# A change to a kernel

A Trainium2 kernel in raw Bass. Each change is traced through the code before it is run; then its result is given, and at the end why.

## The inputs

From the reference program:

~~~python
kernel_name = 'mk_xattn_seq_d1_seqx_r2_51e4e8'
~~~

The reference program's inputs, by name, type and shape:

~~~text
x: float32 [4, 2048, 640]
ctx_768: float32 [4, 154, 384]
L0_xattn_Wq: float32 [640, 640]
L0_xattn_Wk: float32 [384, 640]
L0_xattn_Wv: float32 [384, 640]
L0_xattn_Wq_ca: float32 [4, 640]
L0_xattn_Wk_ca: float32 [384, 640]
L0_xattn_Wv_ca: float32 [384, 640]
L0_xattn_Wout: float32 [640, 640]
L0_xattn_b_out: float32 [640]
~~~

## The kernel

This version passes the check below. Parts that the changes do not touch are left out, as marked.

~~~python
from contextlib import ExitStack
import numpy as np
import concourse.bass as bass
from concourse import mybir
F32 = mybir.dt.float32
F32R = mybir.dt.float32r
ACT = mybir.ActivationFunctionType
ALU = mybir.AluOpType
AX_X = mybir.AxisListType.X
B, S, HID = 4, 2048, 640
HEADS, DH = 8, 80
CAD, TOK, CTX = 384, 4, 154
KEYS = CTX - TOK
SCALE = float(DH) ** -0.5
P = 128
KT = HID // P
CT = CAD // P
CHUNK = 512
CHUNKS = S // CHUNK
ST = CHUNK // P
NST = S // P
VW = DH + 1
REM = KEYS - P
GRP = 4
HT = HEADS * TOK
HALF = HID // 2
BH = B * HT
ROW_OF = np.linspace(0, CAD - 1, S).astype(np.int64)
WIN0 = [int(ROW_OF[CHUNK * i]) for i in range(CHUNKS)]
WIN = max(int(ROW_OF[CHUNK * i + CHUNK - 1]) - WIN0[i] + 1 for i in range(CHUNKS))
TILE_HEADS = [[h for h in range(HEADS) if h * DH < (j + 1) * P and (h + 1) * DH > j * P] for j in range(KT)]
PAIRS = [(j, h) for j in range(KT) for h in TILE_HEADS[j]]
PAIR_AT = {jh: n for n, jh in enumerate(PAIRS)}
BANK_HEADS = [[0, 1, 2], [3, 4, 5], [6, 7]]
def score_runs():
    runs = []
    for bank, heads in enumerate(BANK_HEADS):
        for j in range(KT):
            own = [h for h in TILE_HEADS[j] if h in heads]
            if own:
                runs.append((bank, j, own[0], len(own)))
    return runs
RUNS = score_runs()
SLOTS = S // P
def turns():
    order = [("x", 0, kt) for kt in range(KT)] + [("q", 0, j) for j in range(KT)] + [("gather", 0)]
    for s in range(SLOTS):
        c, t = divmod(s, ST)
        ahead = c + 1 < CHUNKS
        if t == ST - 1 and ahead:
            order += [("q", c + 1, j) for j in range(KT)]
        order += [("p", s, part) for part in range(3)]
        if ahead:
            order += [("x", c + 1, kt) for kt in X_TURNS[t]]
        if t == 0 and c:
            order.append(("gather", c))
        order += [("o", s, 0), ("o", s, 1)]
    used, copied, use, bank = [0, 0], [0, 0], {}, 1
    for name in order:
        bank = name[2] if name[0] == "o" else 1 - bank
        use[name] = (bank, used[bank], copied[bank])
        used[bank] += 1
        copied[bank] += name[0] != "o"
    return use, used, copied
X_TURNS = [[], [0, 1], [2, 3, 4], []]
T_USE, T_USED, T_COPIED = turns()
T_HIGH = {}
for _use in T_USE:
    if _use[0] in "xq":
        T_HIGH[_use] = len(T_HIGH)
T_HIGHS = len(T_HIGH)
START = 1
G_ORDER = [("x", 0, 0), ("x", 1, 1), ("x", 2, 0), ("x", 3, 1), ("x", 4, 0)]
G_USE, G_TOTAL = {}, [0, 0]
for _name, _n, _bank in G_ORDER:
    G_USE[(_name, _n, _bank)] = G_TOTAL[_bank]
    G_TOTAL[_bank] += 1
def constants():
# ... lines 79 to 95 left out
    spread = np.tile(np.eye(TOK, dtype=np.float32), (1, 3 * HEADS))
    return {"spread": spread, "ident": ident, "head_of": head_of, "block_of": block_of, "pick": pick, "rem_of": rem_of,
            "last_row": last_row, "hi_lo": hi_lo}
class Steps:
    def __init__(self, eng, sem, rounds, per_round):
        self.eng, self.sem, self.base, self.per_round, self.n = eng, sem, rounds * per_round, per_round, 0
    def done(self, instruction):
        instruction.then_inc(self.sem, 1)
        self.n += 1
        self.eng.wait_ge(self.sem, self.base + self.n)
    def close(self):
        assert self.n == self.per_round, (self.n, self.per_round)
def cross_attention(nc, x, ctx, Wq, Wk, Wv, Wq_ca, Wk_ca, Wv_ca, Wout, b_out,
                    c_ident, c_head_of, c_block_of, c_pick, c_rem_of, c_last_row, c_hi_lo, c_spread, out):
    with ExitStack() as stack:
        def sb(name, shape, dt=F32):
            return stack.enter_context(nc.sbuf_tensor(name, shape, dt))
        def sem(name):
            return stack.enter_context(nc.semaphore(name))
# ... lines 115 to 122 left out
        wo_h, wo_l = sb("wo_h", [P, KT, HID], F32R), sb("wo_l", [P, KT, HID], F32R)
        wg_h, wg_l = sb("wg_h", [P, KT, 3 * HT], F32R), sb("wg_l", [P, KT, 3 * HT], F32R)
        m2 = sb("m2", [VW, HEADS, B, HT + 1])
        vw2_b = sb("vw2_b", [3 * HT + 2, HID], F32R)
        vw2_all = nc.dram_tensor("vw2_all", (3 * HT + 2, B, HID), F32, kind="Internal").ap()
        xc = sb("xc", [P, 2 * ST, HID])
        xt_h, xt_l = sb("xt_h", [P, KT, CHUNK], F32R), sb("xt_l", [P, KT, CHUNK], F32R)
# ... lines 130 to 138 left out
        ctx_in = hsu
        enc_t = sb("enc_t", [P, CT, KEYS])
        unit_max = sb("unit_max", [P, 2, 2 * CT])
        row_max = sb("row_max", [P, 2, CT])
        z_rec = sb("z_rec", [WIN, CHUNKS])
        z_norm = sb("z_norm", [WIN, CHUNKS, HT])
        s2 = sb("s2", [WIN, CHUNKS, HT])
        s2_max = sb("s2_max", [WIN, CHUNKS * HEADS])
        p2 = sb("p2", [WIN, CHUNKS, HT])
        p2_rep = sb("p2_rep", [WIN, CHUNKS, 3, HT])
        p2_chunk = sb("p2_chunk", [WIN, 3 * HT])
        pick = sb("pick", [WIN, CHUNK])
        p2_rows = sb("p2_rows", [3 * HT + 2, CHUNK], F32R)
        keys_h, keys_l = sb("keys_h", [P, len(PAIRS), KEYS], F32R), sb("keys_l", [P, len(PAIRS), KEYS], F32R)
        v_main = sb("v_main", [P, HEADS, VW])
        v_rem = sb("v_rem", [GRP * REM, 2, GRP, VW])
        v_tail = sb("v_tail", [REM, HID])
        qt_h, qt_l = sb("qt_h", [P, KT, CHUNK], F32R), sb("qt_l", [P, KT, CHUNK], F32R)
        g = qt_l[0:3 * HT + 1, 0:CHUNKS, :].rearrange("p j s -> p (j s)")
        o_norm = sb("o_norm", [P, HID])
        probs = sb("probs", [P, HEADS, KEYS])
        probs_rem = sb("probs_rem", [P, HEADS, REM])
        probs_t = sb("probs_t", [P, HEADS + 2, P])
        neg_max = sb("neg_max", [P, 2, HEADS])
        o_rec = sb("o_rec", [P, HEADS])
        ot_h, ot_l = sb("ot_h", [P, HID], F32R), sb("ot_l", [P, HID], F32R)
        o_tile = sb("o_tile", [P, 2, HID])
        stage_w = xc[:, 0:KT, :]
        wq_t = [xc[:, KT + j, :] for j in range(3)] + [o_norm[:, :], probs_t[:, 5:10, :].rearrange("p a b -> p (a b)")]
        v2_bd = cawork[:, 0:KT * B * 3 * HT].rearrange("p (j b n) -> p j b n", j=KT, b=B)
        vw2 = xt_h[:, :, :].rearrange("p j s -> p (j s)").rearrange("p (b n) -> p b n", b=B)
        k2_bd = probs_t[:, 0:KT, :]
        wqca_in, bias_in, ca_rows = o_tile[0:TOK, 0, :], o_tile[3 * HT:3 * HT + 2, 0, :], o_tile[0:B * TOK, 1, 0:CAD]
        bias_tmp = o_tile[3 * HT:3 * HT + 2, 1, :]
        small_t = sb("small_t", [P, CT * B * TOK + KT * TOK])
        ca_t = small_t[:, 0:CT * B * TOK].rearrange("p (k n) -> p k n", k=CT)
        wqca_t = small_t[:, CT * B * TOK:].rearrange("p (k n) -> p k n", k=KT)
        kv2_t = sb("kv2_t", [P, 2, KT, B * TOK])
        wg_full = probs[:, 0:2, :].rearrange("p a b -> p (a b)")[:, 0:KT * HT].rearrange("p (k n) -> p k n", k=KT)
        ps_t = stack.enter_context(nc.psum_tensor("ps_t", [P, 2, 512], F32))
        ps_s = stack.enter_context(nc.psum_tensor("ps_s", [P, 3, 512], F32))
        ps_w = stack.enter_context(nc.psum_tensor("ps_w", [P, 3, 512], F32))
        ps_t_flat = ps_t[:, :, :].rearrange("p a b -> p (a b)")
        ps_s_flat = ps_s[:, :, :].rearrange("p a b -> p (a b)")
        ps_w_flat = ps_w[:, :, :].rearrange("p a b -> p (a b)")
        su_in, su_wout_in, su_pe, su_dve = sem("su_in"), sem("su_wout_in"), sem("su_pe"), sem("su_dve")
        dve_setup, dve_batch, dve_head, dve_p2, dve_tile = (
            sem("dve_setup"), sem("dve_batch"), sem("dve_head"), sem("dve_p2"), sem("dve_tile"))
        kv_in, enc_full, enc_ready, kv_full, keys_ready, vals_ready, v_rem_in = (
            sem("kv_in"), sem("enc_full"), sem("enc_ready"), sem("kv_full"), sem("keys_ready"),
            sem("vals_ready"), sem("v_rem_in"))
# ... lines 190 to 205 left out
        s_full, nmax_ready, p_ready, rem_ready = sem("s_full"), sem("nmax_ready"), sem("p_ready"), sem("rem_ready")
        ov_full, on_ready, ot_high, ot_low, y_full, ya_ready, y_ready = (
            sem("ov_full"), sem("on_ready"), sem("ot_high"), sem("ot_low"), sem("y_full"),
            sem("ya_ready"), sem("y_ready"))
# ... lines 210 to 213 left out
        SETUP_LOADS = 17
        KV_LOADS = 5
        block = stack.enter_context(nc.Block())
        def bank_of(use):
            return T_USE[use][0]
        def filled(b, use):
            return b * T_USED[T_USE[use][0]] + T_USE[use][1] + 1
        def before(b, use):
            return START + b * T_COPIED[T_USE[use][0]] + T_USE[use][2]
        def copied(b, use):
            return before(b, use) + 1
        def g_turn(n, use):
            return n * G_TOTAL[use[2]] + G_USE[use]
        @block.sync
        def _(sp):
# ... lines 229 to 240 left out
            for b in range(B):
                sp.dma_start(o_tile[b * TOK:(b + 1) * TOK, 1, 0:CAD], ctx[b, KEYS:CTX, :]).then_inc(su_in, 16)
            sp.wait_ge(su_dve, 2)
            sp.dma_start(stage_w, Wout.rearrange("(k p) n -> p k n", p=P)).then_inc(su_wout_in, 16)
# ... lines 245 to 247 left out
            with sp.Fori(0, B) as b:
# ... lines 249 to 256 left out
                def load_x(i, k):
                    sp.dma_start(xc[:, k * ST:(k + 1) * ST, :],
                                 x_rows[bass.ds(b * CHUNKS + i, 1)].rearrange("a p t n -> p (a t) n")).then_inc(xc_in[k], 16)
                def load_head(h, k):
                    sp.dma_start(xh[:, k, :, 0:DH],
                                 x_heads[bass.ds(b, 1), :, :, bass.ds(h * DH, DH)].rearrange("a p s d -> p (a s) d")).then_inc(xh_in[k], 16)
                sp.wait_ge(y_ready, START + b * NST)
                load_x(0, 0)
                load_x(1, 1)
                sp.dma_start(vw2_b[:, :].bitcast(F32), vw2_all[:, bass.ds(b, 1), :].rearrange("p a n -> p (a n)")).then_inc(vw2_in, 16)
                for i in range(2, CHUNKS):
                    sp.wait_ge(gt_full[0], (b * CHUNKS + i - 1) * G_TOTAL[0])
# ... lines 269 to 283 left out
                for c in range(CHUNKS):
                    if c:
                        sp.wait_ge(t_full[bank_of(("gather", c - 1))], filled(b, ("gather", c - 1)))
                    sp.dma_start(pick[:, :], c_pick[c]).then_inc(pick_in, 16)
                    if 1 <= c < CHUNKS - 1:
# ... lines 289 to 291 left out
        def _(pe):
            def mm(out, lhs, rhs, start, stop):
                return nc.tensor.matmul(out, lhs, rhs, start=start, stop=stop, skip_group_check=True)
            def mm3(out, lhs_h, lhs_l, rhs_h, rhs_l, start, stop):
                mm(out, lhs_h, rhs_h, start, False)
                mm(out, lhs_h, rhs_l, False, False)
                return mm(out, lhs_l, rhs_h, False, stop)
            def turned(out, in_):
                k = in_.shape[0]
                return nc.tensor.transpose(out, in_, ident[0:k, 0:k])
            pe.wait_ge(su_in, 16 * SETUP_LOADS)
            def turn_wq(dst, j):
                for k in range(KT):
                    last = turned(dst[:, k * P:(k + 1) * P], stage_w[:, k, j * P:(j + 1) * P])
                return last
# ... lines 307 to 341 left out
            def turn_x(k, kt, bank, full):
                for t in range(ST):
                    last = turned(ps_t[:, bank, t * P:(t + 1) * P], xc[:, k * ST + t, kt * P:(kt + 1) * P])
                last.then_inc(full[bank], 1)
            with pe.Fori(0, B) as b:
# ... lines 347 to 365 left out
                with pe.Fori(0, CHUNKS // 2) as ip:
                    for k in range(2):
# ... lines 368 to 370 left out
                        def turn_for_g(use):
                            pe.wait_ge(gt_free[use[2]], START + g_turn(n, use))
                            turn_x(k, use[1], use[2], gt_full)
                        turn_for_g(G_ORDER[0])
                        turn_for_g(G_ORDER[1])
                        for kt in range(KT):
# ... lines 377 to 380 left out
                            last = mm3(ps_w[0:3 * HT, 0, :], wg_h[:, kt, :], wg_l[:, kt, :], xt_h[:, kt, :],
                                       xt_l[:, kt, :], kt == 0, kt == KT - 1)
                            last.then_inc(gx_used if kt < KT - 1 else g_full, 1)
                            if kt + 2 < KT:
                                turn_for_g(G_ORDER[kt + 2])
                def max_unit(h, k, u):
                    c, half = u // 2, u % 2
                    if not (isinstance(h, int) and h == 0 and u < 2):
                        pe.wait_ge(max_free, (b * HEADS + h) * 2 * CT + u - 1)
                    dst = ps_t if half else ps_s
                    for m in range(2):
                        s0 = (half * 2 + m) * 512
                        last = mm(dst[:, m, :], ca_head[0:3 * HT, k, c * P:(c + 1) * P], g[0:3 * HT, s0:s0 + 512], True, True)
                    last.then_inc(max_full, 1)
                def turn_max(h, k):
                    pe.wait_ge(rmax_ready, b * HEADS + h + 1)
                    pe.wait_ge(z_free, START + b * HEADS + (h - 1 if not isinstance(h, int) or h else 0))
                    for c in range(CT):
                        last = nc.tensor.transpose(ps_w[0:1, 2, c * P:(c + 1) * P], row_max[:, k, c:c + 1], ident[:, :])
                    last.then_inc(rmax_t, 1)
                def weights_sum(h, k):
                    pe.wait_ge(hsu_ready, START + b * HEADS + h + 1)
                    pe.wait_ge(z_free, START + b * HEADS + h)
                    for w in range(CHUNKS):
                        last = mm(ps_w[0:WIN, 2, w * (HT + 1):(w + 1) * (HT + 1)], hsu[0:VW, k, WIN0[w]:WIN0[w] + WIN],
                                  m2[:, h, b, :] if isinstance(h, int) and isinstance(b, int) else
                                  m2[:, bass.ds(h, 1), bass.ds(b, 1), :].rearrange("p a c n -> p (a c n)"), True, True)
                    last.then_inc(z_full, 1)
                def scores(h, k, st):
                    mm(ps_w[:, st % 2, 0:CAD], g[:, st * P:(st + 1) * P], ca_head[:, k, :], True, True).then_inc(sc_full, 1)
                def head(h, k, first, last_one):
                    hh = b * HEADS + h
                    pe.wait_ge(head_ready, hh + 1)
                    scores(h, k, 0)
                    scores(h, k, 1)
                    pe.wait_ge(xh_in[k], 16 * (b * (HEADS // 2) + (h // 2 if isinstance(h, int) else hp) + 1))
                    for st in range(NST):
                        pe.wait_ge(w_ready, hh * NST + st + 1)
                        if st == 0:
                            pe.wait_ge(hsu_ready, START + hh)
                        mm(ps_s[0:VW, 2, 0:CAD], xh[:, k, st, :], caw[:, st % 4, :], st == 0, st == NST - 1).then_inc(w_used, 1)
                        if st + 2 < NST:
                            scores(h, k, st + 2)
# ... lines 424 to 449 left out
                tile0, chunk0 = b * SLOTS, b * CHUNKS
                def turn_for_q(c, kts):
                    if 0 in kts:
                        pe.wait_ge(xc_in[c % 2], 16 * (b * CHUNKS + 2 + c // 2 + 1))
                    for kt in kts:
                        use = ("x", c, kt)
                        pe.wait_ge(t_free[bank_of(use)], before(b, use))
                        turn_x(c % 2, kt, bank_of(use), t_full)
                def queries(c):
                    if c:
                        pe.wait_ge(ot_low, tile0 + c * ST - 1)
                    for j in range(KT):
                        use = ("q", c, j)
                        if j == 0:
                            pe.wait_ge(t_free[bank_of(use)], before(b, use))
                            pe.wait_ge(t_free[1 - bank_of(use)], before(b, ("q", c, 1)))
                        elif j > 1:
                            pe.wait_ge(t_free[bank_of(use)], before(b, use))
                        cols = slice(j * P, (j + 1) * P)
                        for kt in range(KT):
                            last = mm3(ps_t[:, bank_of(use), :], wq_h[:, kt, cols], wq_l[:, kt, cols], xt_h[:, kt, :],
                                       xt_l[:, kt, :], kt == 0, kt == KT - 1)
                        last.then_inc(t_full[bank_of(use)], 1)
                def gather(c):
                    use = ("gather", c)
                    pe.wait_ge(pick_in, 16 * (chunk0 + c + 1))
                    pe.wait_ge(p2c_ready, chunk0 + c + 1)
                    pe.wait_ge(t_free[bank_of(use)], before(b, use))
                    mm(ps_t[0:3 * HT, bank_of(use), :], p2_chunk[:, :], pick[:, :], True, True).then_inc(t_full[bank_of(use)], 1)
                def tile_scores(s):
                    c, t = divmod(s, ST)
                    if s:
                        pe.wait_ge(p_ready, tile0 + s)
                    seen = None
                    for bank, j, h0, hs in RUNS:
                        if t == 0:
                            pe.wait_ge(t_free[bank_of(("q", c, j))], copied(b, ("q", c, j)))
                        c0 = (h0 - BANK_HEADS[bank][0]) * KEYS
                        at = PAIR_AT[(j, h0)]
                        rows = slice(t * P, (t + 1) * P)
                        last = mm3(ps_s[:, bank, c0:c0 + hs * KEYS], qt_h[:, j, rows], qt_l[:, j, rows],
                                   keys_h[:, at:at + hs, :].rearrange("p h k -> p (h k)"),
                                   keys_l[:, at:at + hs, :].rearrange("p h k -> p (h k)"), bank != seen, True)
                        seen = bank
                    last.then_inc(s_full, 1)
                def turn_weights(s):
                    if s:
                        pe.wait_ge(ot_low, tile0 + s)
                    pe.wait_ge(p_ready, tile0 + s + 1)
                    pe.wait_ge(rem_ready, tile0 + s + 1)
                    for part in range(3):
                        use = ("p", s, part)
                        bank = bank_of(use)
                        pe.wait_ge(t_free[bank], before(b, use))
                        if part < 2:
                            for q in range(GRP):
                                last = turned(ps_t[:, bank, q * P:(q + 1) * P], probs[:, GRP * part + q, 0:P])
                        else:
                            for r in range(2):
                                last = turned(ps_t[0:GRP * REM, bank, r * P:(r + 1) * P],
                                              probs_rem[:, GRP * r:GRP * (r + 1), :].rearrange("p q k -> p (q k)"))
                        last.then_inc(t_full[bank], 1)
                def values(s):
                    banks = (2, 0)
                    for r in range(2):
                        use = ("p", s, r)
                        pe.wait_ge(t_free[bank_of(use)], copied(b, use))
                        if r == 1:
                            pe.wait_ge(ya_ready, START + tile0 + s)
                        for q in range(GRP):
                            h = GRP * r + q
                            mm(ps_w[:, banks[r], q * VW:(q + 1) * VW], probs_t[:, h, :], v_main[:, h, :], q == 0, False)
                    use = ("p", s, 2)
                    pe.wait_ge(t_free[bank_of(use)], copied(b, use))
                    for r in range(2):
                        mm(ps_w[:, banks[r], 0:GRP * VW], probs_t[0:GRP * REM, HEADS + r, :],
                           v_rem[:, r, :, :].rearrange("p q v -> p (q v)"), False, True).then_inc(ov_full, 1)
                def turn_o(s):
                    pe.wait_ge(on_ready, tile0 + s + 1)
                    for bank in range(2):
                        pe.wait_ge(t_free[bank], before(b, ("o", s, bank)))
                    for j in range(KT):
                        last = turned(ps_t_flat[:, j * P:(j + 1) * P], o_norm[:, j * P:(j + 1) * P])
                        if j in (3, 4):
                            last.then_inc(t_full[j - 3], 1)
                def project(s, half):
                    c, t = divmod(s, ST)
                    if half == 0:
                        pe.wait_ge(ot_low, tile0 + s + 1)
                        if t == 0:
                            pe.wait_ge(t_free[bank_of(("gather", c))], copied(b, ("gather", c)))
                    else:
                        pe.wait_ge(y_ready, START + tile0 + s)
                    cols = slice(half * HALF, (half + 1) * HALF)
                    for kt in range(KT):
                        rows = slice(kt * P, (kt + 1) * P)
                        mm3(ps_w[:, half, 0:HALF], ot_h[:, rows], ot_l[:, rows], wo_h[:, kt, cols],
                            wo_l[:, kt, cols], kt == 0, False)
                    mm(ps_w[:, half, 0:HALF], p2_rows[:, t * P:(t + 1) * P], vw2_b[:, cols], False, True).then_inc(y_full, 1)
                turn_for_q(0, range(KT))
                queries(0)
                gather(0)
                tile_scores(0)
                pe.wait_ge(vw2_in, 16 * (b + 1))
                for s in range(SLOTS):
                    c, t = divmod(s, ST)
                    if s + 1 < SLOTS:
                        if t == ST - 1:
                            queries(c + 1)
                        tile_scores(s + 1)
                    turn_weights(s)
                    if s:
                        project(s - 1, 0)
                    if c + 1 < CHUNKS:
                        turn_for_q(c + 1, X_TURNS[t])
                    values(s)
                    if s:
                        project(s - 1, 1)
                    if t == 0 and c:
                        gather(c)
                    turn_o(s)
                project(SLOTS - 1, 0)
                project(SLOTS - 1, 1)
        @block.scalar
        def _(act):
            copy, exp = ACT.Copy, ACT.Exp
            act.wait_ge(su_dve, 6)
            act.wait_ge(vw2_out, 16)
            with act.Fori(0, B) as b:
                act.wait_ge(enc_full, b + 1)
                nc.scalar.activation(enc_t[:, :, :].rearrange("p c k -> p (c k)"), ps_t[:, 0, 0:CT * KEYS], copy).then_inc(enc_ready, 1)
                act.wait_ge(kv_full, b + 1)
                for half in range(2):
                    nc.scalar.activation(v_main[:, half * GRP:(half + 1) * GRP, 0:DH],
# ... lines 584 to 587 left out
                with act.Fori(0, CHUNKS // 2) as ip:
                    for k in range(2):
                        n = b * CHUNKS + ip * 2 + k
                        for use in G_ORDER:
# ... lines 592 to 595 left out
                            else:
                                act.wait_ge(g_full, START + n)
                            nc.scalar.activation(xt_h[:, kt, :], ps_t[:, bank, :], copy).then_inc(gx_high, 1)
                def head(h, k):
                    hh = b * HEADS + h
                    for st in range(NST):
                        act.wait_ge(sc_full, START + hh * NST + st + 1)
                        act.wait_ge(w_used, hh * NST + st + 1)
                        nc.scalar.activation(caw[:, st % 4, :], ps_w[:, st % 2, 0:CAD], exp, scale=SCALE).then_inc(w_ready, 1)
                    act.wait_ge(w_used, (hh + 1) * NST + 4)
                    nc.scalar.activation(hsu[0:VW, k, :], ps_s[0:VW, 2, 0:CAD], copy).then_inc(hsu_ready, 1)
                with act.Fori(0, HEADS // 2) as hp:
                    head(hp * 2, 0)
# ... lines 609 to 612 left out
                def high(dst, use):
                    act.wait_ge(t_full[bank_of(use)], filled(b, use))
                    nc.scalar.activation(dst, ps_t[:, bank_of(use), :], copy).then_inc(t_high, 1)
                def turned_weights(dst, src, use):
                    act.wait_ge(t_full[bank_of(use)], filled(b, use))
                    nc.scalar.activation(dst, src, copy).then_inc(t_free[bank_of(use)], 1)
                def weights(s):
                    act.wait_ge(nmax_ready, tile0 + s + 1)
                    for h in range(HEADS):
                        bank, c = h // 3, h % 3
                        last = nc.scalar.activation(probs[:, h, :], ps_s[:, bank, c * KEYS:(c + 1) * KEYS], exp,
                                                    bias=neg_max[:, s % 2, h:h + 1], scale=SCALE)
                    last.then_inc(p_ready, 1)
                def store(s):
                    act.wait_ge(y_ready, START + tile0 + s + 1)
                    act.dma_start(out_rows[bass.ds(tile0 + s, 1)].rearrange("a p n -> p (a n)"),
                                  o_tile[:, s % 2, :]).then_inc(stored[s % 2], 16)
# ... lines 630 to 634 left out
                for s in range(SLOTS):
                    c, t = divmod(s, ST)
                    if t == ST - 1 and c + 1 < CHUNKS:
                        for j in range(KT):
                            high(qt_h[:, j, :], ("q", c + 1, j))
                    use = ("p", s, 0)
                    turned_weights(probs_t[:, 0:GRP, :], ps_t[:, bank_of(use), :].rearrange("p (r s) -> p r s", r=GRP), use)
                    use = ("p", s, 2)
                    turned_weights(probs_t[0:GRP * REM, HEADS:HEADS + 2, :],
                                   ps_t[0:GRP * REM, bank_of(use), 0:2 * P].rearrange("p (r s) -> p r s", r=2), use)
                    if s + 1 < SLOTS:
                        weights(s + 1)
                    if s > 1:
                        store(s - 2)
                    if c + 1 < CHUNKS:
                        for kt in X_TURNS[t]:
                            high(xt_h[:, kt, :], ("x", c + 1, kt))
                    for bank in range(2):
                        act.wait_ge(t_full[bank], filled(b, ("o", s, bank)))
                    nc.scalar.activation(ot_h[:, :], ps_t_flat[:, 0:HID], copy).then_inc(ot_high, 1)
                store(SLOTS - 2)
                store(SLOTS - 1)
            for k in range(2):
                act.wait_ge(stored[k], START + 16 * B * SLOTS // 2)
        @block.vector
        def _(dve):
            v = nc.vector
            dve.wait_ge(su_in, 16 * SETUP_LOADS)
            steps = Steps(dve, dve_setup, 0, 0)
            for started in (s2_ready, y_ready, ya_ready, z_free, hsu_ready, g_ready, g_full, sc_full, *gt_free, *t_free, *stored):
                dve.sem_inc(started, START)
            dve.sem_inc(gx_used, KT - 1)
            dve.sem_inc(w_used, 4)
            v.memset(p2_rows[3 * HT:3 * HT + 2, :].bitcast(F32), 1.0)
            v.memset(v_main[:, :, DH:VW], 1.0)
            v.memset(m2[:, :, :, :], 0.0)
            steps.done(v.memset(v_rem[:, :, :, :], 0.0))
            v.tensor_copy(m2[:, :, :, HT:HT + 1], last_row[:, :].unsqueeze(1).unsqueeze(1).broadcast_to([VW, HEADS, B, 1]))
            for r in range(2):
                v.tensor_copy(v_rem[:, r, :, DH], rem_of[:, :])
            steps.done(v.tensor_copy(wq_h[:, :, :], stage_w))
            v.tensor_tensor(wq_l[:, :, :], stage_w, wq_h[:, :, :], ALU.subtract)
            dve.wait_ge(su_pe, 1)
            for j, src in enumerate((ps_t_flat, ps_s_flat, ps_w_flat)):
                v.tensor_copy(wq_t[j], src[:, 0:HID])
            n = CT * B * TOK + KT * TOK
            steps.done(v.tensor_copy(small_t[:, :], ps_s[:, 2, 0:n]))
            wg_src = wqca_t.unsqueeze(2).broadcast_to([P, KT, HEADS, TOK])
            wg_mask = head_of[:, :, :].unsqueeze(3).broadcast_to([P, KT, HEADS, TOK])
            steps.done(v.tensor_tensor(wg_full.rearrange("p k (h t) -> p k h t", h=HEADS), wg_src, wg_mask, ALU.mult))
            for r in range(3):
                last = v.tensor_copy(wg_h[:, :, r * HT:(r + 1) * HT], wg_full)
            steps.done(last)
            for r in range(3):
                last = v.tensor_tensor(wg_l[:, :, r * HT:(r + 1) * HT], wg_full, wg_h[:, :, 0:HT], ALU.subtract)
            last.then_inc(su_dve, 1)
            dve.wait_ge(su_pe, 2)
            v.tensor_copy(wq_t[3], ps_t_flat[:, 0:HID])
            v.tensor_copy(wq_t[4], ps_s_flat[:, 0:HID])
# ... lines 694 to 728 left out
            last.then_inc(su_dve, 1)
            def low_x(b, n, k, order, turn, high, free):
                for use in order[0:KT]:
                    _, kt, bank = use
                    dve.wait_ge(high, n * KT + kt + 1)
                    v.tensor_tensor(xt_l[:, kt, :], ps_t[:, bank, :], xt_h[:, kt, :], ALU.subtract).then_inc(free[bank], 1)
            with dve.Fori(0, B) as b:
                dve.wait_ge(kv_full, b + 1)
# ... lines 737 to 747 left out
                low = slice(HT, 2 * HT)
                v.tensor_tensor(ca_all[low, :], ps_w[low, 2, 0:CAD], ca_all[low, :], ALU.subtract).then_inc(keys_ready, 1)
                with dve.Fori(0, CHUNKS // 2) as ip:
                    for k in range(2):
# ... lines 752 to 755 left out
                        at = bass.ds(i * CHUNK, CHUNK)
                        v.tensor_copy(g[0:3 * HT, at], ps_w[0:3 * HT, 0, :]).then_inc(g_high, 1)
                        dve.wait_ge(g_high, n + 1)
                        low = slice(2 * HT, 3 * HT)
                        v.tensor_tensor(g[low, at], ps_w[low, 0, :], g[low, at], ALU.subtract).then_inc(g_ready, 1)
                def set_head(h, k):
                    v.tensor_scalar(ca_head[0:3 * HT, k, :], ca_all[:, :],
                                    block_of[:, bass.ds(h, 1)] if not isinstance(h, int) else block_of[:, h:h + 1],
                                    None, ALU.mult).then_inc(head_set, 1)
                def maxima(h, k):
                    first = (b * HEADS + h) * 2 * CT
                    for u in range(2 * CT):
                        dve.wait_ge(max_full, first + u + 1)
                        src = ps_t if u % 2 else ps_s
                        v.tensor_reduce(unit_max[:, k, u:u + 1], src[:, 0:2, :], mybir.AxisListType.XY, ALU.max).then_inc(max_free, 1)
                    dve.wait_ge(max_free, first + 2 * CT)
                    v.tensor_reduce(row_max[:, k, :], unit_max[:, k, :].rearrange("p (c a) -> p c a", a=2), AX_X, ALU.max).then_inc(rmax_ready, 1)
                    dve.wait_ge(rmax_t, b * HEADS + h + 1)
                    v.tensor_scalar(ca_head[3 * HT:3 * HT + 1, k, :], ps_w[0:1, 2, 0:CAD], -1.0, None, ALU.mult).then_inc(head_ready, 1)
                def add_head(h):
                    hh = b * HEADS + h
# ... lines 777 to 787 left out
                def head(h, k, first):
                    dve.wait_ge(sc_full, START + (b * HEADS + h) * NST)
                    set_head(h + 1, 1 - k)
                    if not first:
                        add_head(h - 1)
                    maxima(h + 1, 1 - k)
# ... lines 794 to 807 left out
                steps.done(v.tensor_reduce(s2_max[:, :], by_head(s2), AX_X, ALU.max))
                v.tensor_tensor(by_head(s2), by_head(s2), spread_t, ALU.subtract).then_inc(s2_ready, 1)
                dve.wait_ge(e2_ready, b + 1)
                steps.done(v.tensor_reduce(s2_max[:, :], by_head(p2), AX_X, ALU.add))
# ... lines 812 to 816 left out
                steps.close()
                tile0 = b * SLOTS
                steps = Steps(dve, dve_tile, b, CHUNKS + 3 * SLOTS)
                dve.wait_ge(p2_ready, b + 1)
                def low(dst, high_part, use):
                    dve.wait_ge(t_high, b * T_HIGHS + T_HIGH[use] + 1)
                    v.tensor_tensor(dst, ps_t[:, bank_of(use), :], high_part, ALU.subtract).then_inc(t_free[bank_of(use)], 1)
                def pick_window(c):
                    v.tensor_copy(p2_chunk[:, :], p2_rep[:, c, :, :].rearrange("p r n -> p (r n)")).then_inc(p2c_ready, 1)
                def picked(c):
                    use = ("gather", c)
                    dve.wait_ge(t_full[bank_of(use)], filled(b, use))
                    steps.done(v.tensor_copy(p2_rows[0:3 * HT, :], ps_t[0:3 * HT, bank_of(use), :]))
                    low_rows = slice(2 * HT, 3 * HT)
                    v.tensor_tensor(p2_rows[low_rows, :], ps_t[low_rows, bank_of(use), :], p2_rows[low_rows, :],
                                    ALU.subtract).then_inc(t_free[bank_of(use)], 1)
                def maximum(s):
                    dve.wait_ge(s_full, tile0 + s + 1)
                    v.tensor_reduce(neg_max[:, s % 2, 0:6].rearrange("p (a h) -> p a h", a=2),
                                    ps_s[:, 0:2, 0:3 * KEYS].rearrange("p a (h k) -> p a h k", h=3), AX_X, ALU.max)
                    steps.done(v.tensor_reduce(neg_max[:, s % 2, 6:8], ps_s[:, 2, 0:2 * KEYS].rearrange("p (h k) -> p h k", h=2),
                                               AX_X, ALU.max))
                    v.tensor_scalar(neg_max[:, s % 2, :], neg_max[:, s % 2, :], -SCALE, None, ALU.mult).then_inc(nmax_ready, 1)
                def remaining(s):
                    dve.wait_ge(p_ready, tile0 + s + 1)
                    v.tensor_copy(probs_rem[:, :, :], probs[:, :, P:KEYS]).then_inc(rem_ready, 1)
                def turned_weights(s):
                    use = ("p", s, 1)
                    dve.wait_ge(t_full[bank_of(use)], filled(b, use))
                    v.tensor_copy(probs_t[:, GRP:HEADS, :],
                                  ps_t[:, bank_of(use), :].rearrange("p (r s) -> p r s", r=GRP)).then_inc(t_free[bank_of(use)], 1)
                def normalise(s):
                    for r in range(2):
                        dve.wait_ge(ov_full, (tile0 + s) * 2 + r + 1)
                        o = ps_w[:, 2 if r == 0 else 0, 0:GRP * VW].rearrange("p (q v) -> p q v", q=GRP)
                        steps.done(v.reciprocal(o_rec[:, r * GRP:(r + 1) * GRP], o[:, :, DH]))
                        last = v.tensor_tensor(o_norm[:, r * HALF:(r + 1) * HALF].rearrange("p (q d) -> p q d", q=GRP),
                                               o[:, :, 0:DH],
                                               o_rec[:, r * GRP:(r + 1) * GRP].unsqueeze(2).broadcast_to([P, GRP, DH]), ALU.mult)
                    last.then_inc(on_ready, 1)
                def add_rows(s, half):
                    c, t = divmod(s, ST)
                    if half == 0:
                        dve.wait_ge(stored[s % 2], START + 16 * (b * (SLOTS // 2) + s // 2))
                    dve.wait_ge(y_full, (tile0 + s) * 2 + half + 1)
                    cols = slice(half * HALF, (half + 1) * HALF)
                    v.tensor_tensor(o_tile[:, s % 2, cols], ps_w[:, half, 0:HALF], xc[:, c % 2 * ST + t, cols],
                                    ALU.add).then_inc((ya_ready, y_ready)[half], 1)
                pick_window(0)
                for kt in range(KT):
# ... lines 867 to 871 left out
                for s in range(SLOTS):
                    c, t = divmod(s, ST)
                    remaining(s)
                    if t == ST - 1 and c + 1 < CHUNKS:
                        for j in range(KT):
                            low(qt_l[:, j, :], qt_h[:, j, :], ("q", c + 1, j))
                    if s + 1 < SLOTS:
                        maximum(s + 1)
                    turned_weights(s)
                    if s:
                        add_rows(s - 1, 0)
                    if c + 1 < CHUNKS:
                        for kt in X_TURNS[t]:
                            low(xt_l[:, kt, :], xt_h[:, kt, :], ("x", c + 1, kt))
                    if t == 0 and c:
                        pick_window(c)
                    normalise(s)
                    if s:
                        add_rows(s - 1, 1)
                    if t == 0 and c:
                        picked(c)
                    dve.wait_ge(ot_high, tile0 + s + 1)
                    v.tensor_tensor(ot_l[:, :], ps_t_flat[:, 0:HID], ot_h[:, :], ALU.subtract).then_inc(ot_low, 1)
                add_rows(SLOTS - 1, 0)
                add_rows(SLOTS - 1, 1)
                steps.close()
_INS = ["x", "ctx_768", "L0_xattn_Wq", "L0_xattn_Wk", "L0_xattn_Wv", "L0_xattn_Wq_ca", "L0_xattn_Wk_ca",
        "L0_xattn_Wv_ca", "L0_xattn_Wout", "L0_xattn_b_out"]
_CONSTS = ["ident", "head_of", "block_of", "pick", "rem_of", "last_row", "hi_lo", "spread"]
def kernel(**inputs):
    import concourse.bacc as _bacc
    from concourse.bass_utils import run_bass_kernel_spmd as _run
    nc = _bacc.Bacc("TRN2", target_bir_lowering=False, num_devices=1)
    consts = constants()
    arrays, args = {}, []
    for name, a in [(n, inputs[n]) for n in _INS] + [(n, consts[n]) for n in _CONSTS]:
        a = np.ascontiguousarray(a)
        arrays[f"in_{name}_dram"] = a
        args.append(nc.dram_tensor(f"in_{name}_dram", a.shape, mybir.dt.from_np(a.dtype), kind="ExternalInput").ap())
    out = nc.dram_tensor("out_dram", (B, S, HID), F32, kind="ExternalOutput").ap()
# ... lines 912 to 915 left out
~~~

## The check

Each version is built for the chip and then run in the instruction-level simulator with its race detector on. The run must end, and the outputs must be finite and agree with the reference within bounds. A version can fail by a data race, a semaphore race, a deadlock, NaN or inf, wrong values, a read of memory that it has not written, or a refusal by the build. The simulator fills memory that was never written with NaN and refuses most reads of bytes that still belong to an earlier tile.

## Change 1, to the kernel above

~~~diff
--- before.py
+++ after.py
@@ -51,9 +51,9 @@
             order += [("q", c + 1, j) for j in range(KT)]
         order += [("p", s, part) for part in range(3)]
         if ahead:
-            order += [("x", c + 1, kt) for kt in X_TURNS[t]]
-        if t == 0 and c:
-            order.append(("gather", c))
+            order += [("x", c + 1, kt) for kt in X_EARLY[t] + X_LATE[t]]
+            if t == GATHER_AT:
+                order.append(("gather", c + 1))
         order += [("o", s, 0), ("o", s, 1)]
     used, copied, use, bank = [0, 0], [0, 0], {}, 1
     for name in order:
@@ -62,7 +62,9 @@
         used[bank] += 1
         copied[bank] += name[0] != "o"
     return use, used, copied
-X_TURNS = [[], [0, 1], [2, 3, 4], []]
+X_EARLY = [[], [0, 1], [2, 3], []]
+X_LATE = [[], [], [4], []]
+GATHER_AT = 1
 T_USE, T_USED, T_COPIED = turns()
 T_HIGH = {}
 for _use in T_USE:
@@ -148,7 +150,7 @@
         p2_rep = sb("p2_rep", [WIN, CHUNKS, 3, HT])
         p2_chunk = sb("p2_chunk", [WIN, 3 * HT])
         pick = sb("pick", [WIN, CHUNK])
-        p2_rows = sb("p2_rows", [3 * HT + 2, CHUNK], F32R)
+        p2_rows = sb("p2_rows", [3 * HT + 2, 2, CHUNK], F32R)
         keys_h, keys_l = sb("keys_h", [P, len(PAIRS), KEYS], F32R), sb("keys_l", [P, len(PAIRS), KEYS], F32R)
         v_main = sb("v_main", [P, HEADS, VW])
         v_rem = sb("v_rem", [GRP * REM, 2, GRP, VW])
@@ -492,12 +494,14 @@
                                    keys_l[:, at:at + hs, :].rearrange("p h k -> p (h k)"), bank != seen, True)
                         seen = bank
                     last.then_inc(s_full, 1)
-                def turn_weights(s):
-                    if s:
-                        pe.wait_ge(ot_low, tile0 + s)
-                    pe.wait_ge(p_ready, tile0 + s + 1)
-                    pe.wait_ge(rem_ready, tile0 + s + 1)
-                    for part in range(3):
+                def turn_weights(s, parts):
+                    if parts[0] == 0:
+                        if s:
+                            pe.wait_ge(ot_low, tile0 + s)
+                        pe.wait_ge(p_ready, tile0 + s + 1)
+                    else:
+                        pe.wait_ge(rem_ready, tile0 + s + 1)
+                    for part in parts:
                         use = ("p", s, part)
                         bank = bank_of(use)
                         pe.wait_ge(t_free[bank], before(b, use))
@@ -532,20 +536,24 @@
                         last = turned(ps_t_flat[:, j * P:(j + 1) * P], o_norm[:, j * P:(j + 1) * P])
                         if j in (3, 4):
                             last.then_inc(t_full[j - 3], 1)
-                def project(s, half):
+                def project(s, half, kts=range(KT)):
                     c, t = divmod(s, ST)
-                    if half == 0:
+                    if kts[0]:
+                        pass
+                    elif half == 0:
                         pe.wait_ge(ot_low, tile0 + s + 1)
                         if t == 0:
                             pe.wait_ge(t_free[bank_of(("gather", c))], copied(b, ("gather", c)))
                     else:
                         pe.wait_ge(y_ready, START + tile0 + s)
                     cols = slice(half * HALF, (half + 1) * HALF)
-                    for kt in range(KT):
+                    for kt in kts:
                         rows = slice(kt * P, (kt + 1) * P)
                         mm3(ps_w[:, half, 0:HALF], ot_h[:, rows], ot_l[:, rows], wo_h[:, kt, cols],
                             wo_l[:, kt, cols], kt == 0, False)
-                    mm(ps_w[:, half, 0:HALF], p2_rows[:, t * P:(t + 1) * P], vw2_b[:, cols], False, True).then_inc(y_full, 1)
+                    if kts[-1] == KT - 1:
+                        mm(ps_w[:, half, 0:HALF], p2_rows[:, c % 2, t * P:(t + 1) * P], vw2_b[:, cols], False,
+                           True).then_inc(y_full, 1)
                 turn_for_q(0, range(KT))
                 queries(0)
                 gather(0)
@@ -557,17 +565,22 @@
                         if t == ST - 1:
                             queries(c + 1)
                         tile_scores(s + 1)
-                    turn_weights(s)
+                    turn_weights(s, (0, 1))
                     if s:
                         project(s - 1, 0)
+                    turn_weights(s, (2,))
                     if c + 1 < CHUNKS:
-                        turn_for_q(c + 1, X_TURNS[t])
+                        turn_for_q(c + 1, X_EARLY[t])
                     values(s)
+                    if c + 1 < CHUNKS:
+                        turn_for_q(c + 1, X_LATE[t])
+                        if t == GATHER_AT:
+                            gather(c + 1)
                     if s:
-                        project(s - 1, 1)
-                    if t == 0 and c:
-                        gather(c)
+                        project(s - 1, 1, range(0, 2))
                     turn_o(s)
+                    if s:
+                        project(s - 1, 1, range(2, KT))
                 project(SLOTS - 1, 0)
                 project(SLOTS - 1, 1)
         @block.scalar
@@ -647,7 +660,7 @@
                     if s > 1:
                         store(s - 2)
                     if c + 1 < CHUNKS:
-                        for kt in X_TURNS[t]:
+                        for kt in X_EARLY[t] + X_LATE[t]:
                             high(xt_h[:, kt, :], ("x", c + 1, kt))
                     for bank in range(2):
                         act.wait_ge(t_full[bank], filled(b, ("o", s, bank)))
@@ -665,7 +678,7 @@
                 dve.sem_inc(started, START)
             dve.sem_inc(gx_used, KT - 1)
             dve.sem_inc(w_used, 4)
-            v.memset(p2_rows[3 * HT:3 * HT + 2, :].bitcast(F32), 1.0)
+            v.memset(p2_rows[3 * HT:3 * HT + 2, :, :].bitcast(F32), 1.0)
             v.memset(v_main[:, :, DH:VW], 1.0)
             v.memset(m2[:, :, :, :], 0.0)
             steps.done(v.memset(v_rem[:, :, :, :], 0.0))
@@ -826,9 +839,9 @@
                 def picked(c):
                     use = ("gather", c)
                     dve.wait_ge(t_full[bank_of(use)], filled(b, use))
-                    steps.done(v.tensor_copy(p2_rows[0:3 * HT, :], ps_t[0:3 * HT, bank_of(use), :]))
+                    steps.done(v.tensor_copy(p2_rows[0:3 * HT, c % 2, :], ps_t[0:3 * HT, bank_of(use), :]))
                     low_rows = slice(2 * HT, 3 * HT)
-                    v.tensor_tensor(p2_rows[low_rows, :], ps_t[low_rows, bank_of(use), :], p2_rows[low_rows, :],
+                    v.tensor_tensor(p2_rows[low_rows, c % 2, :], ps_t[low_rows, bank_of(use), :], p2_rows[low_rows, c % 2, :],
                                     ALU.subtract).then_inc(t_free[bank_of(use)], 1)
                 def maximum(s):
                     dve.wait_ge(s_full, tile0 + s + 1)
@@ -881,17 +894,20 @@
                     if s:
                         add_rows(s - 1, 0)
                     if c + 1 < CHUNKS:
-                        for kt in X_TURNS[t]:
+                        for kt in X_EARLY[t]:
                             low(xt_l[:, kt, :], xt_h[:, kt, :], ("x", c + 1, kt))
-                    if t == 0 and c:
-                        pick_window(c)
+                        if t == GATHER_AT:
+                            pick_window(c + 1)
                     normalise(s)
+                    if c + 1 < CHUNKS:
+                        for kt in X_LATE[t]:
+                            low(xt_l[:, kt, :], xt_h[:, kt, :], ("x", c + 1, kt))
+                        if t == GATHER_AT:
+                            picked(c + 1)
+                    dve.wait_ge(ot_high, tile0 + s + 1)
+                    v.tensor_tensor(ot_l[:, :], ps_t_flat[:, 0:HID], ot_h[:, :], ALU.subtract).then_inc(ot_low, 1)
                     if s:
                         add_rows(s - 1, 1)
-                    if t == 0 and c:
-                        picked(c)
-                    dve.wait_ge(ot_high, tile0 + s + 1)
-                    v.tensor_tensor(ot_l[:, :], ps_t_flat[:, 0:HID], ot_h[:, :], ALU.subtract).then_inc(ot_low, 1)
                 add_rows(SLOTS - 1, 0)
                 add_rows(SLOTS - 1, 1)
                 steps.close()
~~~

### Trace

1. The diff, in order.
 - `turns()`: the x uses come from `X_EARLY[t] + X_LATE[t]`. The gather use of chunk c+1 moves to t == 1 of chunk c.
 - Constants: `X_EARLY`, `X_LATE` and `GATHER_AT` replace `X_TURNS`.
 - `p2_rows` becomes [98, 2, 512], which adds 2048 bytes per partition.
 - `turn_weights(s, parts)`: the waits are split over parts (0, 1) and (2,), on `ot_low`, `p_ready`, `rem_ready` and `t_free`.
 - `project(s, half, kts)`: it may run in two pieces. The waits belong to the piece with kts[0] == 0, and the `p2_rows[:, c % 2, ...]` matmul with `y_full` to the piece that ends at 4.
 - PE slot loop: project(s-1, 0) moves before part 2. The late x and the gather follow values. project(s-1, 1) is split around `turn_o(s)`, and this touches `ps_w` bank 1, `ot_h`, `ot_l` and `ps_t`.
 - ACT slot loop: the x list is the early and late lists joined.
 - DVE: the memset covers both halves, `picked` writes half c % 2, `pick_window` and `picked` move to t == 1, and add_rows(s-1, 1) moves after the `ot_l` write.

2. Do the turn counts still match PE's order? At s=1 the list gives p0 bank 0, p1 bank 1, p2 bank 0, x0 bank 1, x1 bank 0, gather(1) bank 1, then the two o uses. PE issues parts 0, 1, 2, then x0 and x1, then values, then gather(1), then turn_o. At s=2 it is p 0/1/0, x2 bank 1, x3 bank 0, x4 bank 1, o. PE issues x2, x3, values, x4. At s=13 `ahead` is false, and `if c + 1 < CHUNKS` skips x and gather on every engine. `T_HIGH` numbers q and x in the same order as ACT's calls of `high`. The counts agree.

3. Does the split of `turn_weights` lose a wait? Parts (0, 1) read `probs` and wait on `p_ready`. Part 2 reads `probs_rem` and waits on `rem_ready`. `remaining(s)` rewrites `probs_rem` only after DVE has passed `ot_high` of s-1, which follows turn_o(s-1) and so part 2 of s-1. That closes it.

4. Can the new order deadlock? At s=1, project(0, 0) needs `ot_low` >= tile0+1, which slot 0 of DVE gives before any wait on `y_full`. add_rows(0, 0) needs the first `y_full` of the slot, which PE issues before part 2. DVE's turned_weights(1) needs only part 1, already issued. values(1) at r == 1 waits for `ya_ready` >= START+tile0+1, given by that add_rows. DVE then serves x0 and x1, copies the window, and normalises after `ov_full`.
 Gather(1) needs `p2c_ready` >= chunk0+2, which `pick_window(1)` gives before normalise, and its pick load, which sync issues once gather(0) is filled. At s=5 gather(2) needs the pick of chunk 2, behind a partly unseen body for c=1. The printed lines do not show what it waits on, so that piece is not judged. No cycle shows in the printed lines.

5. Steps count: `CHUNKS + 3 * SLOTS` is 4 + 48 = 52. There are four `picked` (one before the loop in unprinted lines, then s=1, 5, 9), 16 maxima and 32 reciprocals, which makes 52. `steps.close()` holds if the prologue makes picked(0) and maximum(0), as the old count required.

6. Is `p2_rows` safe with two halves? picked(1) at s=1 writes half 1, while project(0..3) read half 0. picked(2) at s=5 writes half 0. The last reader of half 0 is project(3, 1) in slot 4, and add_rows(3, 1) waited for `y_full` >= (tile0+3)*2+2 in slot 4 before DVE came to slot 5. For the next batch, add_rows(15, 1) waits likewise. The ones rows 96 and 97 are set in both halves by the memset. `p2_chunk` for c+1 is written after picked(c) waited for the old gather. Both are ordered.

7. Is the `y_ready` order kept? project(s-1, 1) waits for START+tile0+s-1, the add of tile s-2, at the end of DVE slot s-1. add_rows(s-1, 1) waits for `y_full` of both halves, which PE gives after turn_o(s). The store of s-2 needs only tile s-2. In the slot loop bank 1 of `ps_w` is written by project half 1 alone and read by add_rows half 1, which waits for `y_full`, while normalise reads banks 2 and 0. No bank clash arises there.

8. What does the piece after `turn_o(s)` read? `project(s - 1, 1, range(2, KT))` runs mm3 on `ot_h[:, rows], ot_l[:, rows]` for kt 2, 3, 4, that is columns 256 to 639, and must see tile s-1. With kts[0] = 2 the branch is `pass`, so nothing is waited for. Are `ot_h` and `ot_l` doubled? `ot_h, ot_l = sb("ot_h", [P, HID], F32R), sb("ot_l", [P, HID], F32R)` is one copy each, and the diff leaves it.

9. Who writes them next? In slot s ACT does `act.wait_ge(t_full[bank], filled(b, ("o", s, bank)))` for both banks, then writes all of `ot_h[:, :]` for tile s. Those two `t_full` increments hang on the transposes for j = 3 and 4 inside `turn_o(s)`. Before the change all of project(s-1, 1) stood ahead of turn_o(s). By the Trainium skill's TensorE page matmuls complete in program order, so those increments also covered the reads. Now nine of the fifteen mm3 matmuls stand behind the increment.

10. Does some other wait hold ACT back? For s=1, the first trip with a split, ACT has done p0, p2 and weights(2), no store, and x0 and x1; then come only the two `t_full` waits. None names `y_full` or a semaphore raised after those matmuls. For s=7 the extra waits are the q turns and store(5), all earlier events. At s=15 nothing is added. So ACT's write of `ot_h` columns 256..639 and PE's reads of tile s-1 are unordered on every slot from 1 to 15.

11. `ot_l` is the same: DVE waits for `ot_high` >= tile0+s+1, which is ACT's copy, then writes `ot_l[:, :]`. add_rows(s-1, 1), whose `y_full` wait would have covered the reads, now stands after that write. A second unordered pair follows.

12. Space grows by 2048 bytes in `p2_rows`. The total cannot be formed, since allocations are left out. The new slices in `picked` keep partitions 0..95 and 64..95 and unit step along the row, so those operands stay legal.

13. Ranking: the counts, the gather move and the second half of `p2_rows` hold on the printed lines. The reads of `ot_h` by project(0, 1, kt 2..4) against ACT's copy in slot 1 have no ordering edge at all, on any schedule, and `ot_l` repeats it. Wrong values could follow too, where the new tile lands first, but the race detector should meet the unordered pair in slot 1 of batch 0. The forecast is a data race on `ot_h`/`ot_l`.

Verdict before the run: it fails with a data race (chance of passing: 3 in 100).

### Result

The version failed with a data race.

~~~text
RaceCondition: Single-core race (core 0)
WRITE(ot_h) without proper synchronization with prior op READ(ot_h) which is PE instruction #967, but this WRITE is only synchronized with PE instructions through #965.
Prior Instruction I-1849 :  PE Matmult out=[dt.float32@ps_w_set+512:[[1536, 128], [1, 320]]] in=[dt.float32r@wo_l_set+1600:[[3200, 128], [1, 320]], dt.float32r@ot_h_set+256:[[640, 128], [1, 128]]] start_tensor_calc=False stop_tensor_calc=False tile_size=(128, 128) tile_position=(0, 0) 
Current Instruction I-4136 : ACT Activation wait:S[t_full1]>=R[Activation_tmp_4133] out=[dt.float32r@ot_h_set:[[640, 128], [1, 640]]] in=[dt.float32@ps_t_set:[[1024, 128], [1, 640]], 0, 1, 0] func=ActivationFunctionType.Copy  update:S[ot_high]++1
~~~

## Trying a fix

Steps 8 to 11 found this. Step 8's kt = 2 matmul is PE #967, which reads `ot_h_set+256`; ACT's `I-4136` writes all 640 columns knowing PE only through #965. The repair must order the columns from 256, and `ot_l`, after `y_full`; columns 0 to 255 may be copied sooner.

~~~diff
--- before.py
+++ after.py
@@ -665,5 +665,8 @@
                     for bank in range(2):
                         act.wait_ge(t_full[bank], filled(b, ("o", s, bank)))
-                    nc.scalar.activation(ot_h[:, :], ps_t_flat[:, 0:HID], copy).then_inc(ot_high, 1)
+                    nc.scalar.activation(ot_h[:, 0:2 * P], ps_t_flat[:, 0:2 * P], copy)
+                    if s:
+                        act.wait_ge(y_full, (tile0 + s) * 2)
+                    nc.scalar.activation(ot_h[:, 2 * P:HID], ps_t_flat[:, 2 * P:HID], copy).then_inc(ot_high, 1)
                 store(SLOTS - 2)
                 store(SLOTS - 1)
~~~

`y_full` reaches (tile0+s)*2 after the last matmul of tile s-1, so the second copy follows every late read, and DVE's `ot_l` write follows through `ot_high`. PE waits for nothing between `turn_o(s)` and that matmul, so no cycle forms. `ot_high` still rises once per tile, and no SBUF is added. The remaining risks are the left-out ACT and sync lines, and a fault in the moved gather that the early stop hid. Chance of passing: 88 in 100.

The patched version passed the check.

The run confirms the cause and the patch, on the simulator only; it was not run on a chip. The patch cures the fault: both writers now follow the reads of tile s-1. It gives up an overlap: columns 256 to 639 of `ot_h`, and all of `ot_l`, wait until the whole tail of `project(s - 1, 1)` is done, the `p2_rows` matmul included. The try's "must" asks for more than the fault needs: the last reads of `ot_h` and `ot_l` are in the kt = 4 matmuls, before `y_full`, and columns 0 to 255 of `ot_l` are read before `turn_o(s)`. An increment on the last kt = 4 matmul (not run), or, where SBUF has room, a second buffer for each operand, would be another way to order them. The early copy of columns 0 to 255 was not tested alone.

## Why change 1 failed

The rule, from the code and the message: a semaphore covers only PE work issued up to its increment. In the first kernel the copy was safe because all of `project(s - 1, 1)` preceded `turn_o(s)` and matmuls complete in program order (the Trainium skill's TensorE page). A chip could be harmed too, since the skill's overview calls unsynced concurrent access a real hazard; whether the bytes go wrong depends on timing (not run).

The trace in hindsight. The forecast of the trace was right, and steps 8 to 10 decided it.

Step 10 has one false phrase: "At s=15 nothing is added". `if s > 1: store(s - 2)` adds store(13), which waits for `y_ready` >= START + tile0 + 14. That covers tile 13, not tile 14's reads, so the finding stands.

Step 11's second pair, on `ot_l`, follows from the code but was not named in the message; in the patched version `ot_high` rises only after the wait on `y_full`, which orders it. Steps 4 and 5 rested partly on left-out lines (the sync body for c = 1 and the DVE prologue). The patched version keeps `GATHER_AT`, the moved gather and the two-half `p2_rows`, and it passed, so the run met no deadlock and no failed step count there.

To carry over. When PE matmuls are moved behind the instruction whose semaphore releases the next writer of their operands, check that each single-copy operand they still read has another edge, or give it one or a second buffer; PE's program order protects only reads issued up to that increment.
